# A change to a kernel

A Trainium2 kernel in raw Bass. Each change is traced through the code before it is run; then its result is given, and at the end why.

## The inputs

From the reference program:

~~~python
kernel_name = 'mk_adaln_attn_ffn_d1_seqx_r4_40bc87'
~~~

The reference program's inputs, by name, type and shape:

~~~text
x: float32 [64, 64, 1024]
cond_128: float32 [64, 128]
fside_S_0: float32 [64]
L0_cond_W0: float32 [128, 128]
L0_cond_b0: float32 [128]
L0_cond_W1: float32 [128, 128]
L0_cond_b1: float32 [128]
L0_cond_W2: float32 [128, 8]
L0_cond_b2: float32 [8]
L0_cond_weight: float32 [8, 64, 64, 1]
L0_cond_bias_k: float32 [8, 64]
L0_attn_Wq: float32 [1024, 32, 32]
L0_attn_bq: float32 [32, 32]
L0_attn_Wk: float32 [1024, 32, 1]
L0_attn_bk: float32 [32, 1]
L0_attn_Wv: float32 [1024, 32, 1]
L0_attn_bv: float32 [32, 1]
L0_cond2_weight: float32 [64, 16, 9]
L0_cond2_c_weight: float32 [64, 128]
L0_ffn_packed_weight: uint8 [512, 1024]
L0_ffn_scale: float32 []
L0_ffn_zero_point: float32 []
L0_ffn_bias: float32 [1024]
~~~

## The kernel

This version passes the check below. Parts that the changes do not touch are left out, as marked.

~~~python
import concourse.bass as bass
from concourse import mybir
from contextlib import ExitStack
F32 = mybir.dt.float32
F32R = mybir.dt.float32r
I32 = mybir.dt.int32
U8 = mybir.dt.uint8
ALU = mybir.AluOpType
ACT = mybir.ActivationFunctionType
AX = mybir.AxisListType
P = 128
B, S, D = 64, 64, 1024
DH, NH = 32, 32
KE = 8
R = D // P
G, CG = 4, 16
TAPS, PAD = 9, 4
UB = 4
TU = 2
UT = UB * S
NU = B // UB
NT = NU * TU
SLOTS = 16
W3 = 3 * DH
MW = P + 1
HALF = D // 2
ZLIM = 1000.0
NX = 5
AT = {}
NCOLS = 0
for _name, _n in (("cond", B), ("w0", P), ("w1", P), ("w2", KE), ("b0", 1), ("b1", 1), ("cbias", G), ("part", 1),
                  ("scale", 1), ("zero", 1), ("b2", KE), ("ffnb", R), ("mixb", P), ("brow", W3)):
    AT[_name] = slice(NCOLS, NCOLS + _n)
    NCOLS += _n
def block_program(nc, xt_in, xc_in, cols, mix_w, wq, wvk, conv_w, ctx_w, packed_t, out):
    ctx = ExitStack()
    with ctx:
        def sb(name, shape, dt=F32):
            return ctx.enter_context(nc.sbuf_tensor(name, shape, dt))
        def ps(name):
            return ctx.enter_context(nc.psum_tensor(name, [P, 512], F32))
        def sem(name):
            return ctx.enter_context(nc.semaphore(name))
        xt = sb("xt", [P, NX, R, UT])
        xc = sb("xc", [P, 2, UB, G, MW])
        c_hi = sb("c_hi", [P, UB, G, MW], F32R)
        c_lo = sb("c_lo", [P, UB, G, MW], F32R)
        w3 = sb("w3", [P, R, W3])
        z_sb = sb("z_sb", [P, 2, TU, W3])
        qkv_bias = sb("qkv_bias", [P, TU, W3])
        prob = sb("prob", [P, TU, DH, DH])
        k_sb = sb("k_sb", [P, TU, DH])
# ... lines 53 to 65 left out
        cw = sb("cw", [P, 2, G, P])
        cw_hi = sb("cw_hi", [P, 2, G, P], F32R)
        cw_lo = sb("cw_lo", [P, 2, G, P], F32R)
        mix_t = sb("mix_t", [P, NT, S])
        packed = sb("packed", [P, R, HALF], U8)
        low4 = sb("low4", [P, R, HALF], U8)
        ctx_sb = sb("ctx_sb", [P, G, P])
# ... lines 73 to 75 left out
        ones = sb("ones", [P, P])
        cols_sb = sb("cols_sb", [P, NCOLS])
        cond_sb, w0_sb, w1_sb, w2_sb, b0_sb, b1_sb, cbias_sb, part_sb, sc, zero, b2_all, ffnb, mixb_all, brow_all = (
            cols_sb[:, at] for at in AT.values())
# ... lines 80 to 88 left out
        u_bias = sb("u_bias", [P, G, B])
# ... lines 90 to 93 left out
        wq_home = [xt[:, 1 + c, :, :].rearrange("p r t -> p (r t)") for c in range(4)]
        mixw = prob[:, 0, :, :].rearrange("p d e -> p (d e)")
        mixw_hi = c_hi[:, :, :, :].rearrange("p n g m -> p (n g m)")[:, 0:D]
        mixw_r = c_lo[:, :, :, :].rearrange("p n g m -> p (n g m)")[:, 0:2 * D].rearrange("p (s h i) -> p s h i", h=2, i=S)
        p_f = [ps("p_f0"), ps("p_f1")]
        p_conv = [ps("p_conv0"), ps("p_conv1")]
        p_ut = [ps("p_ut0"), ps("p_ut1")]
        p_sm = [ps("p_sm0"), ps("p_sm1")]
        p_mixed = p_ut + p_f
        def qkv(a):
            return p_sm[a % 2][:, 0:TU * W3].rearrange("p (t w) -> p t w", t=TU)
        def z_ps(a, t):
            return p_sm[a % 2][:, (TU + t) * W3:(TU + t + 1) * W3]
        def top(a):
            return p_sm[a % 2][:, TU * W3:TU * W3 + TU * DH].rearrange("p (t d) -> p t d", t=TU)
        def num(a):
            return p_sm[a % 2][:, TU * W3 + TU * DH:TU * W3 + 2 * TU * DH].rearrange("p (t d) -> p t d", t=TU)
        def col3(a):
            return p_sm[a % 2][:, 4 * W3:5 * W3]
        def o_tr(a):
            return p_sm[a % 2][:, 0:UT]
        o_dram = nc.dram_tensor("o_dram", [NU, UT, DH], F32).ap()
        s_small = sem("s_small")
        s_mw = sem("s_mw")
        s_wq = [sem(f"s_wq{i}") for i in range(4)]
        s_wvk = sem("s_wvk")
        s_cw = sem("s_cw")
        s_ctx = sem("s_ctx")
        s_pk = sem("s_pk")
# ... lines 123 to 133 left out
        s_act0 = sem("s_act0")
        s_mwh = sem("s_mwh")
        s_mwr = sem("s_mwr")
        s_att = sem("s_att")
        s_mixb = sem("s_mixb")
        s_b3 = sem("s_b3")
        s_mixed = sem("s_mixed")
        s_mixt = sem("s_mixt")
        s_w3 = sem("s_w3")
        s_col = sem("s_col")
        s_colc = sem("s_colc")
        s_zp = sem("s_zp")
        s_flag = sem("s_flag")
        s_rest = sem("s_rest")
        s_nib = sem("s_nib")
# ... lines 149 to 151 left out
        s_z = sem("s_z")
        s_zc = sem("s_zc")
        s_mix = sem("s_mix")
# ... lines 155 to 167 left out
        s_otc = sem("s_otc")
        s_x1 = sem("s_x1")
        s_add = sem("s_add")
        s_ch = sem("s_ch")
        s_cl = sem("s_cl")
        s_conv = sem("s_conv")
# ... lines 174 to 180 left out
        def ut_view(t, b, g):
            return t[:, b % 2, :, :].rearrange("p r (n g c) -> p g n r c", n=UB, g=G)[:, g, :, :, :]
        NI = NU + 3
        Z_SLOT = (1, 6)
        CONV_SLOT = (3, 5, 8, 10)
        UT_SLOT = (7, 9, 11, 12)
        MIX_SLOT = 13
        OT_SLOT = 14
        @block.sync
        def _(eng):
            def load_x(u):
                if u >= NX:
                    eng.wait_ge(s_out[u % NX], 32 * (u // NX))
                eng.dma_start(xt[:, u % NX, :, :], xt_in[u]).then_inc(s_x[u % NX], 16)
            def load_c(u):
                if u >= 2:
                    eng.wait_ge(s_cl, G * (u - 1))
                eng.dma_start(xc[:, u % 2, :, :, :], xc_in[u]).then_inc(s_xc[u % 2], 16)
            def store(d, h):
                eng.wait_ge(s_res, 4 * d + 2 * h + 2)
                eng.dma_start(out[d, :, 4 * h:4 * h + 4, :], xt[:, d % NX, 4 * h:4 * h + 4, :]).then_inc(s_out[d % NX], 16)
            def save_o(a, t):
                eng.wait_ge(s_o, TU * a + t + 1)
                eng.dma_start(o_dram[a, t * P:(t + 1) * P, :], o_sb[:, t, :]).then_inc(s_ow, 16)
            def spread_o(a):
                eng.wait_ge(s_ow, 32 * (a + 1))
                if a >= 2:
                    eng.wait_ge(s_add, 3 * G * (a - 1))
                for r in range(R):
                    eng.dma_start(o_c[r * CG:(r + 1) * CG, a % 2, :, :, :].rearrange("c n g d -> c (n g) d"),
                                  o_dram[a].rearrange("(k c) d -> c k d", c=CG)).then_inc(s_oc[a % 2], 16)
            eng.dma_start(cols_sb[:, :], cols).then_inc(s_small, 16)
            eng.dma_start(mixw, mix_w).then_inc(s_mw, 16)
            for c in range(4):
                eng.dma_start(wq_home[c], wq[:, 2 * c:2 * c + 2, :]).then_inc(s_wq[c], 16)
                if c == 1:
                    load_x(0)
            eng.dma_start(packed[:, :, :], packed_t).then_inc(s_pk, 16)
            eng.wait_ge(s_w3, 1)
            load_x(1)
            load_c(0)
            for u in range(2, NX):
                eng.wait_ge(s_w3, u)
                load_x(u)
                if u == 2:
                    load_c(1)
            for i in range(NI):
                a, d = i, i - 2
                if 0 <= d - 1 < NU:
                    store(d - 1, 1)
                if NX <= i + 2 < NU:
                    load_x(i + 2)
                if a < NU:
                    save_o(a, 0)
                if 2 <= i + 1 < NU:
                    load_c(i + 1)
                if a < NU:
                    save_o(a, 1)
                    spread_o(a)
                if 0 <= d < NU:
                    store(d, 0)
            for k in range(NX):
                eng.wait_ge(s_out[k], 32 * len(range(k, NU, NX)))
        @block.gpsimd
        def _(eng):
            eng.memset(att_r[:, :, :].bitcast(F32), 0.0).then_inc(s_zero, 1)
            eng.memset(ident[:, :], 0.0).then_inc(s_ident, 1)
            eng.wait_ge(s_ident, 1)
            eng.affine_select(out=ident[:, :], in_=ident[:, :], compare_op=ALU.not_equal, fill=1.0,
                              base=0, pattern=[[-1, P]], channel_multiplier=1).then_inc(s_ident, 1)
            eng.memset(ones[:, :], 1.0).then_inc(s_ones, 1)
            eng.wait_ge(s_cw, 16)
            eng.wait_ge(s_mixb, 2)
            eng.tensor_copy(cw_hi[:, :, :, :], cw[:, :, :, :]).then_inc(s_cwh, 1)
            eng.wait_ge(s_cwh, 1)
            eng.tensor_tensor(cw_lo[:, :, :, :], cw[:, :, :, :], cw_hi[:, :, :, :].bitcast(F32), ALU.subtract).then_inc(s_cwl, 1)
            def add_o(b, g):
                x4 = xc[:, b % 2, :, g, 1:MW].rearrange("p n (d j) -> p n d j", j=4)
                x0 = xc[:, b % 2, :, g, 0:P].rearrange("p n (d j) -> p n d j", j=4)
                o = o_c[:, b % 2, :, g, :]
                if g == 0:
                    eng.wait_ge(s_xc[b % 2], 16 * (b // 2 + 1))
                    eng.wait_ge(s_oc[b % 2], 16 * R * (b // 2 + 1))
                else:
                    eng.wait_ge(s_add, 3 * (G * b + g))
                eng.tensor_tensor(x4[:, :, :, 0:3], x4[:, :, :, 0:3], o.unsqueeze(3).broadcast_to([P, UB, DH, 3]), ALU.add).then_inc(s_add, 1)
                eng.tensor_tensor(x4[0:64, :, :, 3], x4[0:64, :, :, 3], o[0:64], ALU.add).then_inc(s_add, 1)
                eng.wait_ge(s_add, 3 * (G * b + g) + 1)
                eng.tensor_tensor(x0[64:P, :, :, 0], x0[64:P, :, :, 0], o[64:P], ALU.add).then_inc(s_add, 1)
            def c_low(b, g):
                eng.wait_ge(s_add, 3 * (G * b + min(g + 2, G)))
                eng.wait_ge(s_ch, G * b + g + 1)
                if b:
                    eng.wait_ge(s_conv, G * (b - 1) + g + 1)
                eng.tensor_tensor(c_lo[:, :, g, :], xc[:, b % 2, :, g, :], c_hi[:, :, g, :].bitcast(F32), ALU.subtract).then_inc(s_cl, 1)
            def residual(b, h):
                if h == 0:
                    eng.wait_ge(s_otc, b + 1)
                    eng.wait_ge(s_z, b + 1)
                x4 = xt[:, b % NX, 4 * h:4 * h + 4, :]
                eng.tensor_tensor(x4, x4, o_t[:, :].unsqueeze(1).broadcast_to([P, 4, UT]), ALU.add).then_inc(s_x1, 1)
            for b in range(NU):
                add_o(b, 0)
                add_o(b, 1)
                c_low(b, 0)
                add_o(b, 2)
                c_low(b, 1)
                add_o(b, 3)
                c_low(b, 2)
                c_low(b, 3)
                residual(b, 0)
                residual(b, 1)
        @block.scalar
        def _(eng):
            eng.dma_start(w3[:, :, DH:W3], wvk).then_inc(s_wvk, 16)
            eng.dma_start(cw[:, :, :, :], conv_w).then_inc(s_cw, 16)
            eng.dma_start(ctx_sb[:, :, :], ctx_w).then_inc(s_ctx, 16)
            for n, bias in enumerate((b0_sb, b1_sb)):
                eng.wait_ge(s_pe0, n + 1)
                eng.activation(h_sb[:, n, :], p_sm[0][:, 64 * n:64 * n + 64], ACT.Gelu, bias=bias).then_inc(s_act0, 1)
            eng.wait_ge(s_att, 3)
            eng.activation(att[:, 1, :], att[:, 0, :], ACT.Exp, accum_out=att_s[:, 2:3]).then_inc(s_act0, 1)
            for m in range(8):
                eng.wait_ge(s_mixed, m + 1)
                for h in range(2):
                    rows = slice(h * S, h * S + S)
                    eng.activation(mix_t[rows, :, 8 * m:8 * m + 8].rearrange("p t s -> p s t"),
                                   p_mixed[m % 4][rows, :].rearrange("p (s b) -> p s b", b=B)[:, :, h::2], ACT.Copy).then_inc(s_mixt, 1)
            def convert_weights(half):
                eng.wait_ge(s_nib, half + 1)
                eng.activation(w_ffn[:, :, :, :].rearrange("p r (q e) m -> p (r q) e m", e=2)[:, :, half, :],
                               (low4, packed)[half][:, :, :].rearrange("p r (q m) -> p (r q) m", m=P), ACT.Identity, bias=zp[:, 4:5]).then_inc(s_wf, 1)
            convert_weights(0)
            eng.wait_ge(s_col, 1)
            eng.activation(col3(0), col3(1), ACT.Copy).then_inc(s_colc, 1)
            def z_copy(a):
                eng.wait_ge(s_z, a + 1)
                if a >= 2:
                    eng.wait_ge(s_mix, a - 1)
                if a == 0:
                    for t in range(TU):
                        ins = eng.activation(z_sb[:, 0, t, :], p_conv[t][:, 0:W3], ACT.Copy)
                    ins.then_inc(s_zc, 1)
                else:
                    eng.activation(z_sb[:, a % 2, :, :].rearrange("p t w -> p (t w)"), p_sm[a % 2][:, TU * W3:2 * TU * W3], ACT.Copy).then_inc(s_zc, 1)
            def exp(a, t):
                eng.wait_ge(s_sub, TU * a + t + 1)
                flat = prob[:, t, :, :].rearrange("p d e -> p (d e)")
                eng.activation(flat, flat, ACT.Exp, scale=float(DH) ** -0.5).then_inc(s_exp, 1)
            def c_high(b, g):
                eng.wait_ge(s_add, 3 * (G * b + g + 1))
                if b:
                    eng.wait_ge(s_conv, G * (b - 1) + g + 1)
                eng.activation(c_hi[:, :, g, :], xc[:, b % 2, :, g, :], ACT.Copy).then_inc(s_ch, 1)
            def u_copy(b, g):
                eng.wait_ge(s_conv, G * b + g + 1)
                if G * b + g >= 2:
                    eng.wait_ge(s_ut, G * b + g - 1)
                if b == 0 and g == 0:
                    eng.wait_ge(s_ub, 1)
                for n in range(UB):
                    ins = eng.activation(u_sb[:, g % 2, n * P:(n + 1) * P], p_conv[g % 2][:, n * P:(n + 1) * P], ACT.Identity,
                                         bias=u_bias[:, g, UB * b + n:UB * b + n + 1], scale=sc)
                ins.then_inc(s_u, 1)
            def u_high(b, g):
                eng.wait_ge(s_ut, G * b + g + 1)
                if b >= 2:
                    eng.wait_ge(s_f, 4 * (b - 1))
                eng.activation(ut_view(u_hi, b, g), p_ut[g % 2][:, :].rearrange("p (n r c) -> p n r c", n=UB, r=R), ACT.Copy).then_inc(s_uh, 1)
            def o_repeat(a):
                eng.wait_ge(s_o, TU * (a + 1))
                if a:
                    eng.wait_ge(s_ot, a)
                eng.activation(o_rep[:, :, :, :], o_sb[:, :, :].unsqueeze(3).broadcast_to([P, TU, DH, 4]), ACT.Copy).then_inc(s_orep, 1)
            def ot_copy(a):
                eng.wait_ge(s_ot, a + 1)
                if a:
                    eng.wait_ge(s_x1, 2 * a)
                eng.activation(o_t[:, :], o_tr(a), ACT.Copy).then_inc(s_otc, 1)
            z_copy(0)
            for i in range(NI):
                a, b = i, i - 1
                A, C, Z = a < NU, 0 <= b < NU, a + 1 < NU
                if C:
                    c_high(b, 0)
                    c_high(b, 1)
# ... lines 367 to 375 left out
                    u_copy(b, 1)
                if Z:
                    z_copy(a + 1)
                if i == 0:
                    convert_weights(1)
                if C:
                    u_high(b, 0)
                    u_copy(b, 2)
# ... lines 384 to 393 left out
        def _(eng):
            eng.wait_ge(s_mw, 16)
            eng.tensor_copy(mixw_hi, mixw).then_inc(s_mwh, 1)
            eng.wait_ge(s_small, 16)
            eng.wait_ge(s_mwh, 1)
            for h in range(2):
                eng.scalar_tensor_tensor(out=mixw_r[:, :, h, :], in0=mixw_hi.bitcast(F32).rearrange("p (s i) -> p s i", i=S), scalar=part_sb,
                                         in1=mixw.rearrange("p (s i) -> p s i", i=S), op0=ALU.mult, op1=ALU.add).then_inc(s_mwr, 1)
            eng.wait_ge(s_pe0, 3)
            eng.tensor_tensor(att[:, 0, :], p_sm[0][0:B, 128:128 + KE], b2_sb, ALU.add).then_inc(s_att, 1)
            eng.wait_ge(s_att, 1)
            eng.tensor_reduce(att_s[:, 0:1], att[:, 0, :], AX.X, ALU.max).then_inc(s_att, 1)
            eng.wait_ge(s_att, 2)
            eng.tensor_scalar(att[:, 0, :], att[:, 0, :], att_s[:, 0:1], None, ALU.subtract).then_inc(s_att, 1)
            eng.wait_ge(s_act0, 3)
            eng.reciprocal(att_s[:, 3:4], att_s[:, 2:3]).then_inc(s_att, 1)
            eng.wait_ge(s_att, 4)
            eng.tensor_scalar(att[:, 2, :], att[:, 1, :], att_s[:, 3:4], None, ALU.mult).then_inc(s_att, 1)
            eng.wait_ge(s_att, 5)
            eng.wait_ge(s_zero, 1)
# ... lines 414 to 416 left out
            eng.wait_ge(s_att, 6)
            eng.tensor_tensor(att_r[:, :, KE:2 * KE], att4, att_r[:, :, 0:KE].bitcast(F32), ALU.subtract).then_inc(s_att, 1)
            eng.wait_ge(s_pe0, 4)
            eng.tensor_copy(att_t[:, :], p_sm[0][:, 192:192 + B]).then_inc(s_att, 1)
            eng.wait_ge(s_pe0, 5)
            eng.tensor_copy(bias3[:, :], p_sm[1][:, 0:W3]).then_inc(s_b3, 1)
            eng.wait_ge(s_pe0, 6)
            for h in range(2):
                eng.tensor_copy(mix_bias[h * S:h * S + S, :], p_sm[0][h * S:h * S + S, 256 + h:256 + B:2]).then_inc(s_mixb, 1)
            for c in range(4):
                eng.wait_ge(s_wq[c], 16)
                eng.tensor_reduce(w3[:, 2 * c:2 * c + 2, 0:DH],
                                  wq_home[c].rearrange("p (t d h) -> p t d h", t=2, h=NH), AX.X, ALU.add).then_inc(s_w3, 1)
            eng.tensor_scalar(zp[:, 1:2], zero, ZLIM, -ZLIM, ALU.min, ALU.max).then_inc(s_zp, 1)
            eng.wait_ge(s_zp, 1)
            eng.tensor_copy(zi[:, :], zp[:, 1:2]).then_inc(s_zp, 1)
            eng.wait_ge(s_zp, 2)
            eng.tensor_copy(zp[:, 2:3], zi[:, :]).then_inc(s_zp, 1)
            eng.wait_ge(s_zp, 3)
            eng.tensor_tensor(zp[:, 3:4], zp[:, 2:3], zero, ALU.subtract).then_inc(s_zp, 1)
            eng.tensor_scalar(zp[:, 4:5], zp[:, 2:3], -1.0, None, ALU.mult).then_inc(s_zp, 1)
            eng.wait_ge(s_zp, 4)
            rest = zp[:, 3:4].broadcast_to([P, P])
            eng.tensor_scalar(flag[0:1, 0:1], zp[0:1, 3:4], 0.0, None, ALU.not_equal).then_inc(s_flag, 1)
            eng.tensor_copy(rest_hi[:, :], rest).then_inc(s_rest, 1)
            eng.wait_ge(s_rest, 1)
            eng.tensor_tensor(rest_lo[:, :], rest, rest_hi[:, :].bitcast(F32), ALU.subtract).then_inc(s_rest, 1)
            def unpack():
                eng.wait_ge(s_pk, 16)
                eng.wait_ge(s_zp, 5)
                eng.tensor_scalar(low4[:, :, :], packed[:, :, :], 15, None, ALU.bitwise_and).then_inc(s_nib, 1)
                eng.wait_ge(s_nib, 1)
                eng.tensor_scalar(packed[:, :, :], packed[:, :, :], 4, None, ALU.logical_shift_right).then_inc(s_nib, 1)
            def bias_of_u():
                eng.wait_ge(s_cb, 1)
                for g in range(G):
                    ins = eng.tensor_scalar(u_bias[:, g, :], p_f[0][:, B * g:B * g + B], cbias_sb[:, g:g + 1], sc, ALU.add, ALU.mult)
                ins.then_inc(s_ub, 1)
            def down(v):
                return v.unsqueeze(2).broadcast_to([P, DH, DH])
            def along(v):
                return v.unsqueeze(1).broadcast_to([P, DH, DH])
            def softmax_top(a):
                eng.wait_ge(s_mix, a + 1)
                for t in range(TU):
                    eng.scalar_tensor_tensor(out=qkv_bias[:, t, :], in0=col3(a), scalar=mix_bias[:, TU * a + t:TU * a + t + 1],
                                             in1=bias3[:, :], op0=ALU.mult, op1=ALU.add).then_inc(s_qb, 1)
                eng.wait_ge(s_qb, TU * (a + 1))
                eng.tensor_tensor(k_sb[:, :, :], qkv(a)[:, :, 2 * DH:W3], qkv_bias[:, :, 2 * DH:W3], ALU.add).then_inc(s_qkv, 1)
                eng.tensor_tensor(qkv(a)[:, :, 0:2 * DH], qkv(a)[:, :, 0:2 * DH], qkv_bias[:, :, 0:2 * DH], ALU.add).then_inc(s_qkv, 1)
                q, k = qkv(a)[:, :, 0:DH], k_sb[:, :, :]
                eng.wait_ge(s_qkv, 2 * a + 1)
                for dst, op in ((k_max, ALU.max), (k_min, ALU.min)):
                    eng.tensor_reduce(dst[:, :], k, AX.X, op).then_inc(s_top, 1)
                eng.wait_ge(s_qkv, 2 * a + 2)
                for n, (dst, src) in enumerate(((top(a), k_max), (top2[:, :, :], k_min))):
                    eng.wait_ge(s_top, 5 * a + n + 1)
                    eng.tensor_tensor(dst, q, src[:, :].unsqueeze(2).broadcast_to([P, TU, DH]), ALU.mult).then_inc(s_top, 1)
                eng.wait_ge(s_top, 5 * a + 4)
                eng.tensor_tensor(top(a), top(a), top2[:, :, :], ALU.max).then_inc(s_top, 1)
            def score(a, t):
                eng.tensor_tensor(prob[:, t, :, :], down(qkv(a)[:, t, 0:DH]), along(k_sb[:, t, :]), ALU.mult).then_inc(s_score, 1)
            def subtract(a, t):
                eng.wait_ge(s_score, TU * a + t + 1)
                eng.wait_ge(s_top, 5 * a + 5)
                eng.tensor_tensor(prob[:, t, :, :], prob[:, t, :, :], down(top(a)[:, t, :]), ALU.subtract).then_inc(s_sub, 1)
            def sum_exp(a, t):
                eng.wait_ge(s_exp, TU * a + t + 1)
                eng.tensor_reduce(den[:, t, :], prob[:, t, :, :], AX.X, ALU.add).then_inc(s_den, 1)
            def times_v(a, t):
                eng.wait_ge(s_den, TU * a + t + 1)
                eng.tensor_tensor(prob[:, t, :, :], prob[:, t, :, :], along(qkv(a)[:, t, DH:2 * DH]), ALU.mult).then_inc(s_pv, 1)
            def sum_v(a, t):
                eng.wait_ge(s_pv, TU * a + t + 1)
                eng.tensor_reduce(num(a)[:, t, :], prob[:, t, :, :], AX.X, ALU.add).then_inc(s_num, 1)
            def divide(a, t):
                eng.reciprocal(rden[:, t, :], den[:, t, :]).then_inc(s_rden, 1)
                eng.wait_ge(s_num, TU * a + t + 1)
                eng.wait_ge(s_rden, TU * a + t + 1)
                if a:
                    eng.wait_ge(s_orep, a)
                    eng.wait_ge(s_ow, 32 * a)
                eng.tensor_tensor(o_sb[:, t, :], num(a)[:, t, :], rden[:, t, :], ALU.mult).then_inc(s_o, 1)
            def u_low(b, g):
                eng.wait_ge(s_uh, G * b + g + 1)
                eng.tensor_tensor(ut_view(u_lo, b, g), p_ut[g % 2][:, :].rearrange("p (n r c) -> p n r c", n=UB, r=R),
                                  ut_view(u_hi, b, g).bitcast(F32), ALU.subtract).then_inc(s_ul, 1)
            def finish(d, f):
                eng.wait_ge(s_f, 4 * d + f + 1)
                if f == 0:
                    eng.wait_ge(s_x1, 2 * (d + 1))
                for e in range(2):
                    j = 2 * f + e
                    ins = eng.scalar_tensor_tensor(out=xt[:, d % NX, j, :], in0=p_f[f % 2][:, e * UT:(e + 1) * UT], scalar=ffnb[:, j:j + 1],
                                                   in1=xt[:, d % NX, j, :], op0=ALU.add, op1=ALU.add)
                ins.then_inc(s_res, 1)
            unpack()
            for i in range(NI):
                a, b, d = i, i - 1, i - 2
                A, C, F = a < NU, 0 <= b < NU, 0 <= d < NU
                if 0 <= d - 1 < NU:
                    finish(d - 1, 3)
                if A:
                    softmax_top(a)
                    for t in range(TU):
                        score(a, t)
                        subtract(a, t)
                if F:
                    finish(d, 0)
                for t in range(TU):
                    if A:
                        sum_exp(a, t)
                        times_v(a, t)
                        sum_v(a, t)
                        divide(a, t)
                if i == 0:
                    bias_of_u()
                if F:
                    finish(d, 1)
                if C:
# ... lines 537 to 544 left out
        def _(eng):
            mm = eng.matmul
            def project(a, t):
                if t == 0:
                    eng.wait_ge(s_x[a % NX], 16 * (a // NX + 1))
                    if a >= 2:
                        eng.wait_ge(s_otc, a - 1)
                for r in range(R):
                    last = mm(z_ps(a, t), xt[:, a % NX, r, t * P:(t + 1) * P], w3[:, r, :], start=(r == 0), stop=(r == R - 1))
                if t == TU - 1:
                    last.then_inc(s_z, 1)
            def mix(a):
                eng.wait_ge(s_zc, a + 1)
                for t in range(TU):
                    for h in range(2):
                        rows = slice(h * S, h * S + S)
                        last = mm(qkv(a)[rows, t, :], mix_t[rows, TU * a + t, :], z_sb[rows, a % 2, t, :], start=True, stop=True)
                last.then_inc(s_mix, 1)
            def conv(b, g):
                if b == 0 and g == 0:
                    eng.wait_ge(s_cwl, 1)
                if G * b + g >= 2:
                    eng.wait_ge(s_u, G * b + g - 1)
                eng.wait_ge(s_cl, G * b + g + 1)
                n = 0
                for k in range(2):
                    for w, src in ((cw_hi, c_hi), (cw_hi, c_lo), (cw_lo, c_hi)):
                        last = mm(p_conv[g % 2][:, :], w[:, k, g, :], src[:, :, g, k:k + P], start=(n == 0), stop=(n == 5))
                        n += 1
                last.then_inc(s_conv, 1)
            def transpose_u(b, g):
                eng.wait_ge(s_u, G * b + g + 1)
                if G * b + g >= 2:
                    eng.wait_ge(s_ul, G * b + g - 1)
                for n in range(UB):
                    last = eng.transpose(p_ut[g % 2][:, n * P:(n + 1) * P], u_sb[:, g % 2, n * P:(n + 1) * P], ident[:, :])
                last.then_inc(s_ut, 1)
            def transpose_o(a):
                eng.wait_ge(s_orep, a + 1)
                for t in range(TU):
                    last = eng.transpose(o_tr(a)[:, t * P:(t + 1) * P], o_rep[:, t, :, :].rearrange("p d j -> p (d j)"), ident[:, :])
                last.then_inc(s_ot, 1)
            def linear(d, slot):
                f, e, q = slot // 4, (slot % 4) // 2, slot % 2
# ... lines 589 to 595 left out
                        eng.wait_ge(s_ul, G * (d + 1))
                    if 4 * d + f >= 2:
                        eng.wait_ge(s_res, 4 * d + f - 1)
                if q == 1:
                    with eng.If(inexact != 0):
                        for r in range(R):
                            for u in (u_hi, u_lo):
# ... lines 603 to 607 left out
                if e == 1 and q == 1:
                    last.then_inc(s_f, 1)
            eng.wait_ge(s_small, 16)
            mm(p_sm[0][:, 0:B], w0_sb, cond_sb, start=True, stop=True).then_inc(s_pe0, 1)
            eng.wait_ge(s_act0, 1)
            mm(p_sm[0][:, B:2 * B], w1_sb, h_sb[:, 0, :], start=True, stop=True).then_inc(s_pe0, 1)
            eng.wait_ge(s_act0, 2)
            mm(p_sm[0][0:B, 128:128 + KE], h_sb[:, 1, :], w2_sb, start=True, stop=True).then_inc(s_pe0, 1)
            eng.wait_ge(s_att, 8)
            eng.wait_ge(s_ident, 2)
            eng.transpose(p_sm[0][:, 192:192 + B], att_r[:, :, :].rearrange("b j k -> b (j k)").bitcast(F32), ident[0:B, 0:B]).then_inc(s_pe0, 1)
            eng.wait_ge(s_ones, 1)
            mm(p_sm[1][:, 0:W3], ones[0:NH, :], brow_sb, start=True, stop=True).then_inc(s_pe0, 1)
            eng.wait_ge(s_att, 9)
            mm(p_sm[0][:, 256:256 + B], mixb_sb, att_t[0:2 * KE, :].bitcast(F32), start=True, stop=True).then_inc(s_pe0, 1)
            eng.wait_ge(s_mwr, 2)
            for m in range(8):
                rows = slice(32 * (m // 2), 32 * (m // 2) + 3 * KE)
                if m >= 4:
                    eng.wait_ge(s_mixt, 2 * (m - 3))
                for n in range(8):
                    s = 8 * (m % 2) + n
                    last = mm(p_mixed[m % 4][:, B * n:B * n + B], mixw_r[rows, s, :, :].rearrange("k h i -> k (h i)"),
                              att_t[rows, :], start=True, stop=True)
                last.then_inc(s_mixed, 1)
            eng.wait_ge(s_x[0], 16)
            eng.wait_ge(s_wvk, 16)
            eng.wait_ge(s_b3, 1)
            for r in range(R):
                if r % 2 == 0:
                    eng.wait_ge(s_w3, r // 2 + 1)
                for t in range(TU):
                    last = mm(p_conv[t][:, 0:W3], xt[:, 0, r, t * P:(t + 1) * P], w3[:, r, :], start=(r == 0), stop=(r == R - 1))
                last_col = mm(col3(1), ones[:, :], w3[:, r, :], start=(r == 0), stop=(r == R - 1))
                if r == R - 1:
                    last.then_inc(s_z, 1)
                    last_col.then_inc(s_col, 1)
            eng.wait_ge(s_colc, 1)
            eng.wait_ge(s_mixb, 2)
            eng.wait_ge(s_mixt, 16)
            mix(0)
            eng.wait_ge(s_ctx, 16)
            for g in range(G):
                last = mm(p_f[0][:, B * g:B * g + B], ctx_sb[:, g, :], cond_sb, start=True, stop=True)
            last.then_inc(s_cb, 1)
            eng.wait_ge(s_flag, 1)
            inexact = eng.value_load(flag[0:1, 0:1], min_val=0, max_val=1)
            for i in range(NI):
                a, b, d = i, i - 1, i - 2
                for slot in range(SLOTS):
                    if 0 <= d < NU:
# ... lines 659 to 663 left out
                            conv(b, CONV_SLOT.index(slot))
                    if a < NU and slot == OT_SLOT:
                        transpose_o(a)
                    if a + 1 < NU and slot in Z_SLOT:
                        project(a + 1, Z_SLOT.index(slot))
                    if a + 1 < NU and slot == MIX_SLOT:
                        mix(a + 1)
def kernel(**inputs):
# ... lines 672 to 674 left out
    def arr(name):
        return np.asarray(inputs[name])
# ... lines 677 to 681 left out
    conv_w = np.zeros((R, CG, 2, G, R, CG), np.float32)
# ... lines 683 to 689 left out
    mixb[0:2 * KE] = np.tile(arr("L0_cond_bias_k"), (2, 2))
# ... lines 691 to 698 left out
    def rows(v):
        return np.broadcast_to(v.reshape(1, -1), (P, v.size))
    small = {"cond": arr("cond_128").T, "w0": arr("L0_cond_W0"), "w1": arr("L0_cond_W1"), "w2": arr("L0_cond_W2"),
             "b0": arr("L0_cond_b0").reshape(P, 1), "b1": arr("L0_cond_b1").reshape(P, 1),
             "cbias": np.tile(arr("fside_S_0").reshape(G, CG).T, (R, 1)), "part": part,
             "scale": rows(arr("L0_ffn_scale")), "zero": rows(arr("L0_ffn_zero_point")), "b2": rows(arr("L0_cond_b2")),
             "ffnb": arr("L0_ffn_bias").reshape(P, R), "mixb": mixb, "brow": brow}
    ctx_w = arr("L0_cond2_c_weight").T.reshape(P, G, 1, CG)
# ... lines 707 to 718 left out
    for name, a in arrays.items():
        arrays[name] = a = np.ascontiguousarray(a)
        args[name] = nc.dram_tensor(name + "_in", a.shape, mybir.dt.from_np(a.dtype), kind="ExternalInput").ap()
    args["out"] = nc.dram_tensor("out_0", (NU, P, R, UT), F32, kind="ExternalOutput").ap()
# ... lines 723 to 726 left out
~~~

## The check

Each version is built for the chip and then run in the instruction-level simulator with its race detector on. The run must end, and the outputs must be finite and agree with the reference within bounds. A version can fail by a data race, a semaphore race, a deadlock, NaN or inf, wrong values, a read of memory that it has not written, or a refusal by the build. The simulator fills memory that was never written with NaN and refuses most reads of bytes that still belong to an earlier tile. The race detector takes semaphore waits and drains, with what follows from them, as order. Queue order serves between TensorE's matmuls and transposes, except in the row-tile case below; on another engine it does not order a compute instruction's write after an earlier compute instruction's read, whatever the distance. It also counts as data races, when nothing orders them, two engines on one PSUM bank and 32-partition quadrant, reads included; two matmuls from different row tiles of one tiling mode into one bank and quadrant; and two Pool instructions in which different Q7 cores both read or both write the same 16 partitions, the cores being counted from each operand's start partition. A wait on an engine's compute instruction covers its earlier compute instructions. Most reads of SBUF or PSUM bytes last written under another tensor's name are refused, padding included.

## Change 1, to the kernel above

~~~diff
--- before.py
+++ after.py
@@ -5,6 +5,7 @@
 F32R = mybir.dt.float32r
 I32 = mybir.dt.int32
 U8 = mybir.dt.uint8
+U16 = mybir.dt.uint16
 ALU = mybir.AluOpType
 ACT = mybir.ActivationFunctionType
 AX = mybir.AxisListType
@@ -26,6 +27,7 @@
 HALF = D // 2
 ZLIM = 1000.0
 NX = 5
+NZ = 5
 AT = {}
 NCOLS = 0
 for _name, _n in (("cond", B), ("w0", P), ("w1", P), ("w2", KE), ("b0", 1), ("b1", 1), ("cbias", G), ("part", 1),
@@ -46,7 +48,7 @@
         c_hi = sb("c_hi", [P, UB, G, MW], F32R)
         c_lo = sb("c_lo", [P, UB, G, MW], F32R)
         w3 = sb("w3", [P, R, W3])
-        z_sb = sb("z_sb", [P, 2, TU, W3])
+        z_sb = sb("z_sb", [P, NZ, TU, W3])
         qkv_bias = sb("qkv_bias", [P, TU, W3])
         prob = sb("prob", [P, TU, DH, DH])
         k_sb = sb("k_sb", [P, TU, DH])
@@ -102,8 +104,10 @@
         p_mixed = p_ut + p_f
         def qkv(a):
             return p_sm[a % 2][:, 0:TU * W3].rearrange("p (t w) -> p t w", t=TU)
-        def z_ps(a, t):
-            return p_sm[a % 2][:, (TU + t) * W3:(TU + t + 1) * W3]
+        def z_ps(a):
+            if 2 <= a < NZ:
+                return (p_f[0], p_f[1], p_ut[1])[a - 2][:, 0:TU * W3]
+            return p_sm[a % 2][:, TU * W3:2 * TU * W3]
         def top(a):
             return p_sm[a % 2][:, TU * W3:TU * W3 + TU * DH].rearrange("p (t d) -> p t d", t=TU)
         def num(a):
@@ -116,6 +120,7 @@
         s_small = sem("s_small")
         s_mw = sem("s_mw")
         s_wq = [sem(f"s_wq{i}") for i in range(4)]
+        s_half = [sem(f"s_half{c}") for c in (1, 2)]
         s_wvk = sem("s_wvk")
         s_cw = sem("s_cw")
         s_ctx = sem("s_ctx")
@@ -134,12 +139,13 @@
         s_act0 = sem("s_act0")
         s_mwh = sem("s_mwh")
         s_mwr = sem("s_mwr")
+        s_mwd = sem("s_mwd")
         s_att = sem("s_att")
         s_mixb = sem("s_mixb")
         s_b3 = sem("s_b3")
         s_mixed = sem("s_mixed")
         s_mixt = sem("s_mixt")
-        s_w3 = sem("s_w3")
+        s_w3 = [sem(f"s_w3_{c}") for c in range(4)]
         s_col = sem("s_col")
         s_colc = sem("s_colc")
         s_zp = sem("s_zp")
@@ -213,14 +219,14 @@
             eng.dma_start(mixw, mix_w).then_inc(s_mw, 16)
             for c in range(4):
                 eng.dma_start(wq_home[c], wq[:, 2 * c:2 * c + 2, :]).then_inc(s_wq[c], 16)
-                if c == 1:
-                    load_x(0)
+            eng.dma_start(w3[:, :, DH:W3], wvk).then_inc(s_wvk, 16)
+            load_x(0)
             eng.dma_start(packed[:, :, :], packed_t).then_inc(s_pk, 16)
-            eng.wait_ge(s_w3, 1)
-            load_x(1)
+            eng.dma_start(cw[:, :, :, :], conv_w).then_inc(s_cw, 16)
             load_c(0)
-            for u in range(2, NX):
-                eng.wait_ge(s_w3, u)
+            eng.dma_start(ctx_sb[:, :, :], ctx_w).then_inc(s_ctx, 16)
+            for u in range(1, NX):
+                eng.wait_ge(s_w3[u - 1], 1)
                 load_x(u)
                 if u == 2:
                     load_c(1)
@@ -249,8 +255,13 @@
             eng.affine_select(out=ident[:, :], in_=ident[:, :], compare_op=ALU.not_equal, fill=1.0,
                               base=0, pattern=[[-1, P]], channel_multiplier=1).then_inc(s_ident, 1)
             eng.memset(ones[:, :], 1.0).then_inc(s_ones, 1)
+            eng.wait_ge(s_mwr, 1)
+            eng.tensor_copy(mixw_r[:, :, 1, :], mixw_r[:, :, 0, :].bitcast(F32)).then_inc(s_mwd, 1)
+            for c in (1, 2):
+                heads = wq_home[c].rearrange("p (k h) -> p k h", h=NH)
+                eng.wait_ge(s_wq[c], 16)
+                eng.tensor_tensor(heads[:, :, 0:NH // 2], heads[:, :, 0:NH // 2], heads[:, :, NH // 2:NH], ALU.add).then_inc(s_half[c - 1], 1)
             eng.wait_ge(s_cw, 16)
-            eng.wait_ge(s_mixb, 2)
             eng.tensor_copy(cw_hi[:, :, :, :], cw[:, :, :, :]).then_inc(s_cwh, 1)
             eng.wait_ge(s_cwh, 1)
             eng.tensor_tensor(cw_lo[:, :, :, :], cw[:, :, :, :], cw_hi[:, :, :, :].bitcast(F32), ALU.subtract).then_inc(s_cwl, 1)
@@ -270,8 +281,7 @@
             def c_low(b, g):
                 eng.wait_ge(s_add, 3 * (G * b + min(g + 2, G)))
                 eng.wait_ge(s_ch, G * b + g + 1)
-                if b:
-                    eng.wait_ge(s_conv, G * (b - 1) + g + 1)
+                eng.wait_ge(s_conv, G * (b - 1) + g + 1)
                 eng.tensor_tensor(c_lo[:, :, g, :], xc[:, b % 2, :, g, :], c_hi[:, :, g, :].bitcast(F32), ALU.subtract).then_inc(s_cl, 1)
             def residual(b, h):
                 if h == 0:
@@ -282,19 +292,19 @@
             for b in range(NU):
                 add_o(b, 0)
                 add_o(b, 1)
-                c_low(b, 0)
+                if b:
+                    c_low(b, 0)
                 add_o(b, 2)
-                c_low(b, 1)
+                if b:
+                    c_low(b, 1)
                 add_o(b, 3)
-                c_low(b, 2)
-                c_low(b, 3)
+                if b:
+                    c_low(b, 2)
+                    c_low(b, 3)
                 residual(b, 0)
                 residual(b, 1)
         @block.scalar
         def _(eng):
-            eng.dma_start(w3[:, :, DH:W3], wvk).then_inc(s_wvk, 16)
-            eng.dma_start(cw[:, :, :, :], conv_w).then_inc(s_cw, 16)
-            eng.dma_start(ctx_sb[:, :, :], ctx_w).then_inc(s_ctx, 16)
             for n, bias in enumerate((b0_sb, b1_sb)):
                 eng.wait_ge(s_pe0, n + 1)
                 eng.activation(h_sb[:, n, :], p_sm[0][:, 64 * n:64 * n + 64], ACT.Gelu, bias=bias).then_inc(s_act0, 1)
@@ -308,21 +318,22 @@
                                    p_mixed[m % 4][rows, :].rearrange("p (s b) -> p s b", b=B)[:, :, h::2], ACT.Copy).then_inc(s_mixt, 1)
             def convert_weights(half):
                 eng.wait_ge(s_nib, half + 1)
+                eng.wait_ge(s_zp, 5)
                 eng.activation(w_ffn[:, :, :, :].rearrange("p r (q e) m -> p (r q) e m", e=2)[:, :, half, :],
                                (low4, packed)[half][:, :, :].rearrange("p r (q m) -> p (r q) m", m=P), ACT.Identity, bias=zp[:, 4:5]).then_inc(s_wf, 1)
-            convert_weights(0)
             eng.wait_ge(s_col, 1)
+            eng.wait_ge(s_mixb, 2)
             eng.activation(col3(0), col3(1), ACT.Copy).then_inc(s_colc, 1)
             def z_copy(a):
                 eng.wait_ge(s_z, a + 1)
-                if a >= 2:
-                    eng.wait_ge(s_mix, a - 1)
+                if a >= NZ:
+                    eng.wait_ge(s_mix, a - NZ + 1)
                 if a == 0:
                     for t in range(TU):
                         ins = eng.activation(z_sb[:, 0, t, :], p_conv[t][:, 0:W3], ACT.Copy)
                     ins.then_inc(s_zc, 1)
                 else:
-                    eng.activation(z_sb[:, a % 2, :, :].rearrange("p t w -> p (t w)"), p_sm[a % 2][:, TU * W3:2 * TU * W3], ACT.Copy).then_inc(s_zc, 1)
+                    eng.activation(z_sb[:, a % NZ, :, :].rearrange("p t w -> p (t w)"), z_ps(a), ACT.Copy).then_inc(s_zc, 1)
             def exp(a, t):
                 eng.wait_ge(s_sub, TU * a + t + 1)
                 flat = prob[:, t, :, :].rearrange("p d e -> p (d e)")
@@ -358,9 +369,35 @@
                     eng.wait_ge(s_x1, 2 * a)
                 eng.activation(o_t[:, :], o_tr(a), ACT.Copy).then_inc(s_otc, 1)
             z_copy(0)
-            for i in range(NI):
+            z_copy(1)
+            exp(0, 0)
+            exp(0, 1)
+            z_copy(2)
+            convert_weights(0)
+            z_copy(3)
+            o_repeat(0)
+            z_copy(4)
+            ot_copy(0)
+            convert_weights(1)
+            exp(1, 0)
+            c_high(0, 0)
+            exp(1, 1)
+            c_high(0, 1)
+            u_copy(0, 0)
+            c_high(0, 2)
+            u_copy(0, 1)
+            u_high(0, 0)
+            c_high(0, 3)
+            u_copy(0, 2)
+            u_high(0, 1)
+            u_copy(0, 3)
+            u_high(0, 2)
+            u_high(0, 3)
+            o_repeat(1)
+            ot_copy(1)
+            for i in range(2, NI):
                 a, b = i, i - 1
-                A, C, Z = a < NU, 0 <= b < NU, a + 1 < NU
+                A, C, Z = a < NU, 0 <= b < NU, NZ <= a + 1 < NU
                 if C:
                     c_high(b, 0)
                     c_high(b, 1)
@@ -376,8 +413,6 @@
                     u_copy(b, 1)
                 if Z:
                     z_copy(a + 1)
-                if i == 0:
-                    convert_weights(1)
                 if C:
                     u_high(b, 0)
                     u_copy(b, 2)
@@ -396,9 +431,8 @@
             eng.tensor_copy(mixw_hi, mixw).then_inc(s_mwh, 1)
             eng.wait_ge(s_small, 16)
             eng.wait_ge(s_mwh, 1)
-            for h in range(2):
-                eng.scalar_tensor_tensor(out=mixw_r[:, :, h, :], in0=mixw_hi.bitcast(F32).rearrange("p (s i) -> p s i", i=S), scalar=part_sb,
-                                         in1=mixw.rearrange("p (s i) -> p s i", i=S), op0=ALU.mult, op1=ALU.add).then_inc(s_mwr, 1)
+            eng.scalar_tensor_tensor(out=mixw_r[:, :, 0, :], in0=mixw_hi.bitcast(F32).rearrange("p (s i) -> p s i", i=S), scalar=part_sb,
+                                     in1=mixw.rearrange("p (s i) -> p s i", i=S), op0=ALU.mult, op1=ALU.add).then_inc(s_mwr, 1)
             eng.wait_ge(s_pe0, 3)
             eng.tensor_tensor(att[:, 0, :], p_sm[0][0:B, 128:128 + KE], b2_sb, ALU.add).then_inc(s_att, 1)
             eng.wait_ge(s_att, 1)
@@ -418,15 +452,19 @@
             eng.tensor_tensor(att_r[:, :, KE:2 * KE], att4, att_r[:, :, 0:KE].bitcast(F32), ALU.subtract).then_inc(s_att, 1)
             eng.wait_ge(s_pe0, 4)
             eng.tensor_copy(att_t[:, :], p_sm[0][:, 192:192 + B]).then_inc(s_att, 1)
+            for c in range(4):
+                n = NH // 2 if c in (1, 2) else NH
+                if c in (1, 2):
+                    eng.wait_ge(s_half[c - 1], 1)
+                else:
+                    eng.wait_ge(s_wq[c], 16)
+                eng.tensor_reduce(w3[:, 2 * c:2 * c + 2, 0:DH],
+                                  wq_home[c].rearrange("p (t d h) -> p t d h", t=2, h=NH)[:, :, :, 0:n], AX.X, ALU.add).then_inc(s_w3[c], 1)
             eng.wait_ge(s_pe0, 5)
             eng.tensor_copy(bias3[:, :], p_sm[1][:, 0:W3]).then_inc(s_b3, 1)
             eng.wait_ge(s_pe0, 6)
             for h in range(2):
                 eng.tensor_copy(mix_bias[h * S:h * S + S, :], p_sm[0][h * S:h * S + S, 256 + h:256 + B:2]).then_inc(s_mixb, 1)
-            for c in range(4):
-                eng.wait_ge(s_wq[c], 16)
-                eng.tensor_reduce(w3[:, 2 * c:2 * c + 2, 0:DH],
-                                  wq_home[c].rearrange("p (t d h) -> p t d h", t=2, h=NH), AX.X, ALU.add).then_inc(s_w3, 1)
             eng.tensor_scalar(zp[:, 1:2], zero, ZLIM, -ZLIM, ALU.min, ALU.max).then_inc(s_zp, 1)
             eng.wait_ge(s_zp, 1)
             eng.tensor_copy(zi[:, :], zp[:, 1:2]).then_inc(s_zp, 1)
@@ -441,16 +479,15 @@
             eng.tensor_copy(rest_hi[:, :], rest).then_inc(s_rest, 1)
             eng.wait_ge(s_rest, 1)
             eng.tensor_tensor(rest_lo[:, :], rest, rest_hi[:, :].bitcast(F32), ALU.subtract).then_inc(s_rest, 1)
-            def unpack():
-                eng.wait_ge(s_pk, 16)
-                eng.wait_ge(s_zp, 5)
-                eng.tensor_scalar(low4[:, :, :], packed[:, :, :], 15, None, ALU.bitwise_and).then_inc(s_nib, 1)
-                eng.wait_ge(s_nib, 1)
-                eng.tensor_scalar(packed[:, :, :], packed[:, :, :], 4, None, ALU.logical_shift_right).then_inc(s_nib, 1)
+            eng.wait_ge(s_pk, 16)
+            pairs, low = packed[:, :, :].bitcast(U16), low4[:, :, :].bitcast(U16)
+            eng.tensor_scalar(low, pairs, 0x0F0F, None, ALU.bitwise_and).then_inc(s_nib, 1)
+            eng.wait_ge(s_nib, 1)
+            eng.tensor_scalar(pairs, pairs, 4, 0x0F0F, ALU.logical_shift_right, ALU.bitwise_and).then_inc(s_nib, 1)
             def bias_of_u():
                 eng.wait_ge(s_cb, 1)
                 for g in range(G):
-                    ins = eng.tensor_scalar(u_bias[:, g, :], p_f[0][:, B * g:B * g + B], cbias_sb[:, g:g + 1], sc, ALU.add, ALU.mult)
+                    ins = eng.tensor_scalar(u_bias[:, g, :], p_ut[0][:, B * g:B * g + B], cbias_sb[:, g:g + 1], sc, ALU.add, ALU.mult)
                 ins.then_inc(s_ub, 1)
             def down(v):
                 return v.unsqueeze(2).broadcast_to([P, DH, DH])
@@ -510,27 +547,52 @@
                     ins = eng.scalar_tensor_tensor(out=xt[:, d % NX, j, :], in0=p_f[f % 2][:, e * UT:(e + 1) * UT], scalar=ffnb[:, j:j + 1],
                                                    in1=xt[:, d % NX, j, :], op0=ALU.add, op1=ALU.add)
                 ins.then_inc(s_res, 1)
-            unpack()
-            for i in range(NI):
+            def c_low0(g):
+                eng.wait_ge(s_ch, g + 1)
+                eng.tensor_tensor(c_lo[:, :, g, :], xc[:, 0, :, g, :], c_hi[:, :, g, :].bitcast(F32), ALU.subtract).then_inc(s_cl, 1)
+            def attend(a, t):
+                sum_exp(a, t)
+                times_v(a, t)
+                sum_v(a, t)
+                divide(a, t)
+            def scores(a):
+                softmax_top(a)
+                for t in range(TU):
+                    score(a, t)
+                    subtract(a, t)
+            scores(0)
+            attend(0, 0)
+            attend(0, 1)
+            bias_of_u()
+            scores(1)
+            c_low0(0)
+            sum_exp(1, 0)
+            c_low0(1)
+            times_v(1, 0)
+            sum_v(1, 0)
+            c_low0(2)
+            c_low0(3)
+            divide(1, 0)
+            u_low(0, 0)
+            sum_exp(1, 1)
+            u_low(0, 1)
+            times_v(1, 1)
+            u_low(0, 2)
+            u_low(0, 3)
+            sum_v(1, 1)
+            divide(1, 1)
+            for i in range(2, NI):
                 a, b, d = i, i - 1, i - 2
                 A, C, F = a < NU, 0 <= b < NU, 0 <= d < NU
                 if 0 <= d - 1 < NU:
                     finish(d - 1, 3)
                 if A:
-                    softmax_top(a)
-                    for t in range(TU):
-                        score(a, t)
-                        subtract(a, t)
+                    scores(a)
                 if F:
                     finish(d, 0)
-                for t in range(TU):
-                    if A:
-                        sum_exp(a, t)
-                        times_v(a, t)
-                        sum_v(a, t)
-                        divide(a, t)
-                if i == 0:
-                    bias_of_u()
+                if A:
+                    attend(a, 0)
+                    attend(a, 1)
                 if F:
                     finish(d, 1)
                 if C:
@@ -547,18 +609,20 @@
             def project(a, t):
                 if t == 0:
                     eng.wait_ge(s_x[a % NX], 16 * (a // NX + 1))
-                    if a >= 2:
+                    if a >= NZ:
                         eng.wait_ge(s_otc, a - 1)
                 for r in range(R):
-                    last = mm(z_ps(a, t), xt[:, a % NX, r, t * P:(t + 1) * P], w3[:, r, :], start=(r == 0), stop=(r == R - 1))
+                    last = mm(z_ps(a)[:, t * W3:(t + 1) * W3], xt[:, a % NX, r, t * P:(t + 1) * P], w3[:, r, :], start=(r == 0), stop=(r == R - 1))
                 if t == TU - 1:
                     last.then_inc(s_z, 1)
             def mix(a):
                 eng.wait_ge(s_zc, a + 1)
+                if a >= 2:
+                    eng.wait_ge(s_otc, a - 1)
                 for t in range(TU):
                     for h in range(2):
                         rows = slice(h * S, h * S + S)
-                        last = mm(qkv(a)[rows, t, :], mix_t[rows, TU * a + t, :], z_sb[rows, a % 2, t, :], start=True, stop=True)
+                        last = mm(qkv(a)[rows, t, :], mix_t[rows, TU * a + t, :], z_sb[rows, a % NZ, t, :], start=True, stop=True)
                 last.then_inc(s_mix, 1)
             def conv(b, g):
                 if b == 0 and g == 0:
@@ -574,6 +638,8 @@
                 last.then_inc(s_conv, 1)
             def transpose_u(b, g):
                 eng.wait_ge(s_u, G * b + g + 1)
+                if b == 0 and g == 1:
+                    eng.wait_ge(s_zc, 5)
                 if G * b + g >= 2:
                     eng.wait_ge(s_ul, G * b + g - 1)
                 for n in range(UB):
@@ -596,6 +662,8 @@
                         eng.wait_ge(s_ul, G * (d + 1))
                     if 4 * d + f >= 2:
                         eng.wait_ge(s_res, 4 * d + f - 1)
+                    else:
+                        eng.wait_ge(s_zc, 3 + f)
                 if q == 1:
                     with eng.If(inexact != 0):
                         for r in range(R):
@@ -620,7 +688,8 @@
             mm(p_sm[1][:, 0:W3], ones[0:NH, :], brow_sb, start=True, stop=True).then_inc(s_pe0, 1)
             eng.wait_ge(s_att, 9)
             mm(p_sm[0][:, 256:256 + B], mixb_sb, att_t[0:2 * KE, :].bitcast(F32), start=True, stop=True).then_inc(s_pe0, 1)
-            eng.wait_ge(s_mwr, 2)
+            eng.wait_ge(s_mwr, 1)
+            eng.wait_ge(s_mwd, 1)
             for m in range(8):
                 rows = slice(32 * (m // 2), 32 * (m // 2) + 3 * KE)
                 if m >= 4:
@@ -632,27 +701,33 @@
                 last.then_inc(s_mixed, 1)
             eng.wait_ge(s_x[0], 16)
             eng.wait_ge(s_wvk, 16)
+            for r in range(R):
+                if r % 2 == 0:
+                    eng.wait_ge(s_w3[r // 2], 1)
+                for t in range(TU):
+                    last = mm(p_conv[t][:, 0:W3], xt[:, 0, r, t * P:(t + 1) * P], w3[:, r, :], start=(r == 0), stop=(r == R - 1))
+            last.then_inc(s_z, 1)
             eng.wait_ge(s_b3, 1)
             for r in range(R):
-                if r % 2 == 0:
-                    eng.wait_ge(s_w3, r // 2 + 1)
-                for t in range(TU):
-                    last = mm(p_conv[t][:, 0:W3], xt[:, 0, r, t * P:(t + 1) * P], w3[:, r, :], start=(r == 0), stop=(r == R - 1))
-                last_col = mm(col3(1), ones[:, :], w3[:, r, :], start=(r == 0), stop=(r == R - 1))
-                if r == R - 1:
-                    last.then_inc(s_z, 1)
-                    last_col.then_inc(s_col, 1)
+                last = mm(col3(1), ones[:, :], w3[:, r, :], start=(r == 0), stop=(r == R - 1))
+            last.then_inc(s_col, 1)
             eng.wait_ge(s_colc, 1)
             eng.wait_ge(s_mixb, 2)
             eng.wait_ge(s_mixt, 16)
             mix(0)
             eng.wait_ge(s_ctx, 16)
             for g in range(G):
-                last = mm(p_f[0][:, B * g:B * g + B], ctx_sb[:, g, :], cond_sb, start=True, stop=True)
+                last = mm(p_ut[0][:, B * g:B * g + B], ctx_sb[:, g, :], cond_sb, start=True, stop=True)
             last.then_inc(s_cb, 1)
+            for a in range(1, NZ):
+                for t in range(TU):
+                    project(a, t)
+                if a == 2:
+                    mix(1)
+            transpose_o(0)
             eng.wait_ge(s_flag, 1)
             inexact = eng.value_load(flag[0:1, 0:1], min_val=0, max_val=1)
-            for i in range(NI):
+            for i in range(1, NI):
                 a, b, d = i, i - 1, i - 2
                 for slot in range(SLOTS):
                     if 0 <= d < NU:
@@ -664,7 +739,7 @@
                             conv(b, CONV_SLOT.index(slot))
                     if a < NU and slot == OT_SLOT:
                         transpose_o(a)
-                    if a + 1 < NU and slot in Z_SLOT:
+                    if NZ <= a + 1 < NU and slot in Z_SLOT:
                         project(a + 1, Z_SLOT.index(slot))
                     if a + 1 < NU and slot == MIX_SLOT:
                         mix(a + 1)
~~~

### Trace

1. The hunks, in order.
- `U16`, `NZ = 5`; `z_sb` grows to 5 slots.
- `z_ps(2..4)` moves to `p_f[0]`, `p_f[1]`, `p_ut[1]`.
- New semaphores `s_half`, `s_mwd`; `s_w3` becomes four.
- Sync takes the `wvk`, `cw` and `ctx` loads; `load_x(u)` waits on `s_w3[u-1]`.
- Pool copies `mixw_r` half 1, halves the heads of `wq_home[1..2]`, and drops the `s_mixb` wait.
- Pool skips `c_low` for b = 0.
- ScalarE: `s_zp` and `s_mixb` waits, `z_copy` mod 5, hand-written trips 0 and 1.
- VectorE: one `mixw_r` half, `w3` reduce moved earlier, uint16 unpack, `bias_of_u` from `p_ut[0]`, `c_low0`, hand-written trips.
- TensorE: waits in `project`, `mix`, `transpose_u`, `linear`; `col3(1)` gets its own loop; context matmul into `p_ut[0]`; projections 1 to 4 up front.

2. The `wq_home` chain. `wq_home[c]` is `xt` slot 1+c. Pool waits `s_wq[c]`, adds heads 16:32 into 0:16 and raises `s_half`. VectorE then reduces `[..., 0:16]` for c = 1, 2 and all 32 heads for c = 0, 3, so the sum is the same. `load_x(u)` overwrites slot u only after `s_w3[u-1]`, the reduce of that slot.

3. `mixw_r`. Pool's copy waits `s_mwr` 1, and TensorE waits `s_mwr` 1 and `s_mwd` 1. Both halves held the same value in the old loop too. `c_low0` overwrites these `c_lo` bytes after `scores(0)`, whose `s_mix` wait follows the mixing matmuls.

4. `p_sm` at setup. The reduce no longer follows the `mix_bias` copies, so can the ScalarE write of `col3(0)` meet VectorE's read of `p_sm[0]`? The added `eng.wait_ge(s_mixb, 2)` closes it. The `col3(1)` matmuls wait `s_b3`. `project(1)` writes `p_sm[1][:, 192:384]` after `s_colc` 1, and `mix(1)` waits `s_zc` 2.

5. Borrowed banks. `s_mixt` 16 before `mix(0)` frees `p_ut` and `p_f`.
- `p_ut[0]`: `bias_of_u` reads it; `transpose_u(0,0)` waits `s_u` 1, and `u_copy(0,0)` waits `s_ub` 1.
- `p_ut[1]`: `z_copy(4)` raises `s_zc` to 5, the value `transpose_u(0,1)` waits for.
- `p_f[0]`, `p_f[1]`: `s_zc` 3 and 4 are `z_copy(2)` and `z_copy(3)`, matching `3 + f`. The enclosing condition in `linear` is left out.

6. Later trips. `mix(2)` writes `p_sm[0]` after `s_otc` 1, which is `ot_copy(0)`. `project(5)` waits `s_otc` 4, `ot_copy(3)` on `p_sm[1]`. `z_copy(5)` writes slot 0 after `s_mix` 1; `z_copy(15)` writes slot 0 after `s_mix` 11, `mix(10)`, the previous reader of that slot.

7. Unpack. The Trainium skill, "DVE: scalar operands, raw-bit mode, write accounting and state across instructions", states that AND and logical shifts are exact on raw bits and that a uint16 stream is zero-extended. `(x >> 4) & 0x0F0F` therefore gives each byte's high nibble. `convert_weights` now carries the `s_zp` 5 wait for its bias.

8. Deadlock and the shared counter `s_cl`. ScalarE `c_high(0,3)` follows `u_high(0,0)`, which needs `transpose_u(0,0)` (slot 7 by `UT_SLOT`) and `s_cl` 2; `c_low0(1)` supplies it. `conv(0,3)` needs `s_cl` 4, raised before `u_low(0,0)`. `z_copy(4)` needs `project(4)`, issued ahead of `transpose_o(0)`. No cycle appears. VectorE now makes increments 1 to 4 of `s_cl` and Pool makes the rest. Pool's first is `c_low(1,0)`, behind `s_oc[1]`, which follows `divide(1,1)` and so `c_low0(3)`; the increments stay ordered.

9. The waits removed with `c_low(0, g)`. Each carried `eng.wait_ge(s_add, 3 * (G * b + min(g + 2, G)))`: 6, 9, 12, 12. The 6 and 9 are repeated by `add_o(0,2)` and `add_o(0,3)`, which wait `3 * g`. The 12 is not repeated. Pool's b = 0 stream now ends:
- `add_o(0,3)`, third instruction: `tensor_tensor(x0[64:P, ...], x0[64:P, ...], o[64:P])`, raising `s_add` to 12.
- `residual(0,0)`: waits `s_otc` 1 and `s_z` 1, then adds on `xt[:, 0, 0:4, :]` over all 128 partitions.

Counted from the start partition 64, the first has cores 0 to 3 on partitions 64 to 127. The second has cores 4 to 7 there. Both read and both write those partitions, which is the case the check counts as a race when nothing orders the two.

10. Do the remaining waits order them? `s_z` 1 comes from the setup matmuls. `s_otc` 1 is `ot_copy(0)`, which stands in the ScalarE stream before `c_high(0,0)`, the first ScalarE wait on `s_add`. It follows `transpose_o(0)`, `o_repeat(0)` and `divide(0,1)`, none of which depends on `s_add`. The Trainium skill, "GPSIMD Engine Reference", warns that consecutive Pool instructions are no barrier between Q7 cores: a core starts the next instruction once its own share is done. The pair is unordered.

11. Does it matter that one touches `xc` and `o_c`, the other `xt` and `o_t`? The check's rule is worded by 16-partition group, not by bytes. The passing code agrees with that reading: `c_low(b,0)` uses group 0 yet waits for `s_add` 6, the end of group 1, whose bytes it does not touch. `add_o(b,g)` likewise waits on the disjoint group g-1.

12. Other Pool neighbours. The `mixw_r` copy, the head adds and the `cw_hi` copy all start at partition 0, so each core keeps its own partitions. `add_o(1,0)` follows `s_add` 12 through `s_oc[1]`, `divide(1,1)`, `c_low0(3)` and `s_ch` 4. For b ≥ 1, `c_low(b,2)` still waits for the full count before `residual`.

13. Weighing. The banks, slots and counters of steps 2 to 8 are each closed by a quoted wait. A refusal of the uint16 two-op `tensor_scalar` at build time is a small possibility that no printed line supports. The fault of steps 9 to 11 is a missing order on every schedule, met at `residual(0,0)`. The forecast is a data race on Pool between the last add of `add_o(0,3)` and `residual(0,0)` on partitions 64 to 127. A pass would need the detector to apply that rule only to shared bytes.

Verdict before the run: it fails with a data race (chance of passing: 14 in 100).

### Result

The version failed with a data race.

~~~text
RaceCondition: Serialization hazard (Pool instruction with Q7 core 0 reading SBUF partitions 64-79 then Pool instruction with Q7 core 4 reading SBUF partitions 64-79): the earlier instruction is Pool instruction #26 and engine Pool is only synchronized with Pool instructions through #24 when the current instruction issues; two Q7 cores both reading, or both writing, the same 16 SBUF partitions at the same time can corrupt data and hang the Pool engine (seen on trn2 hardware). Make the Pool engine wait for the earlier instruction's completion before it issues the current one.
Earlier instruction:
I-453 :  PL TensorTensor wait:S[s_add]>=10 out=[dt.float32@xc_set+264579:[[4128, 64], [516, 4], [4, 32]]] in=[dt.float32@xc_set+264579:[[4128, 64], [516, 4], [4, 32]], dt.float32@o_c_set+65632:[[1024, 64], [128, 4], [1, 32]]] op=AluOpType.add  update:S[s_add]++1
Current instruction:
I-456 :  PL TensorTensor wait:S[s_z]>=1 out=[dt.float32@xt_set:[[10240, 128], [1, 1024]]] in=[dt.float32@xt_set:[[10240, 128], [1, 1024]], dt.float32@o_t_set:[[256, 128], [0, 4], [1, 256]]] op=AluOpType.add  update:S[s_x1]++1
~~~

## Trying a fix

Steps 9 to 11 found it: #26, I-453, which waits `s_add` 10, is the last add of `add_o(0,3)`; I-456 is `residual(0,0)`. Pool is synchronized only through #24, so cores 0 and 4 meet on partitions 64-79. `residual` needs the full `s_add` count.

~~~diff
--- before.py
+++ after.py
@@ -286,4 +286,5 @@
             def residual(b, h):
                 if h == 0:
+                    eng.wait_ge(s_add, 3 * G * (b + 1))
                     eng.wait_ge(s_otc, b + 1)
                     eng.wait_ge(s_z, b + 1)
~~~

For b = 0 the wait is for 12, raised by #26 itself, so both residual adds follow it. For later b, `c_low(b, 2)` already waits for the same count. The counted adds stand earlier in the Pool stream, so no cycle arises. Other offset pairs keep a wait: `add_o(b, g)` and `c_low` carry theirs. The remaining risk is a second fault, in the rewritten trips or the borrowed banks, hidden behind the first. Chance of passing: 85 in 100.

The patched version passed the check.

The pass confirms that one wait in `residual` closes the reported pair, and no second fault appeared under this check; the patched version was not run on a chip. The patch cures the fault: it gives up only the overlap of the last two adds of `add_o(0, 3)` with the residual adds of b = 0. For b ≥ 1 the wait repeats the count of `c_low(b, 2)`. No other printed place needs the same mend. No run tested the hunks one by one.

## Why change 1 failed

The rule that decides comes from the check and the message: two Q7 cores may not both read, or both write, the same 16 partitions unordered, whatever the tensors. In the passing kernel `c_low(0, 2)` stood between the two calls and waited for the full count; the `if b:` guards took that wait away. The message says that such overlap can corrupt data and hang Pool on trn2 (not run here).

The trace in hindsight. Steps 9 and 10 decided it: the waits 6, 9, 12, 12 recount correctly, 12 is not repeated, and `s_otc` 1 and `s_z` 1 do not depend on `s_add`. The failing result settles step 11 and the closing doubt of step 13: the rule applies across `xc`, `o_c` and `xt`, `o_t`.

Step 5 rested on left-out lines of `linear`, and step 8 on the left-out slot dispatch. The patched version keeps the uint16 unpack and passed, so the build refusal raised in step 13 does not occur.

To carry over. When a call is moved off the Pool stream, list the waits that leave with it and recheck the new neighbours. Two Pool instructions whose operands start at different partitions, so that different Q7 cores both read or both write the same 16 partitions, need an order between them even when the tensors differ: a wait on the first one's semaphore, another wait from which that order follows, or an explicit drain on Pool. Here the starts are 64 and 0.
